# A change to a kernel

A Trainium2 kernel in raw Bass. Each change is traced through the code before it is run; then its result is given, and at the end why.

## The inputs

From the reference program:

~~~python
kernel_name = 'mk_cond_seq_d2_seqx_r2_cb07d2'
~~~

The reference program's inputs, by name, type and shape:

~~~text
x: float32 [32, 128, 512]
cond_2048: float32 [32, 1024]
mask_BxS_ik0: int32 [32, 128]
mask_BxSx1_fk1: float32 [32, 128, 1]
L0_cond_norm_scale: float32 [512]
L0_cond_norm_bias: float32 [512]
L0_cond_Wq: float32 [512, 512]
L0_cond_bq: float32 [512]
L0_cond_Wk: float32 [512, 512]
L0_cond_bk: float32 [512]
L0_cond_Wv: float32 [512, 512]
L0_cond_bv: float32 [512]
L0_cond_film_emb_W: float32 [1024, 1024]
L0_cond_film_emb_b: float32 [1024]
L0_cond_film_norm_scale: float32 [512]
L0_cond_film_norm_bias: float32 [512]
L0_cond_film_out_W: float32 [512, 512]
L0_cond_film_out_b: float32 [512]
L1_cond_ln_w: float32 [512]
L1_cond_ln_b: float32 [512]
L1_cond_Wq: float32 [512, 512]
L1_cond_bq: float32 [512]
L1_cond_Wk: float32 [512, 512]
L1_cond_bk: float32 [512]
L1_cond_Wv: float32 [512, 512]
L1_cond_bv: float32 [512]
L1_cond_W_emb: float32 [1024, 1024]
L1_cond_b_emb: float32 [1024]
L1_cond_ln2_w: float32 [512]
L1_cond_ln2_b: float32 [512]
L1_cond_W_out: float32 [512, 512]
L1_cond_b_out: float32 [512]
~~~

## The kernel

This version passes the check below.

~~~python
from contextlib import ExitStack
import concourse.bass as bass
from concourse import mybir
F32 = mybir.dt.float32
F32R = mybir.dt.float32r
I32 = mybir.dt.int32
ALU = mybir.AluOpType
ACT = mybir.ActivationFunctionType
AX = mybir.AxisListType
P = 128
VECTORS = ["norm_scale", "norm_bias", "bk", "film_scale", "film_bias", "film_b"]
MATS = ["k", "v", "q", "o"]
EPS = 1e-5
BIG = 2.0 ** 127
HUGE = 3.0e38
def build_blocks(nc, x, cond, mask0, mask1, weights, film_w, vec_rows, bias_rows, out):
    B, T, D = x.shape
    E = cond.shape[1]
    C = D // P
    EC = E // P
    NT = 2 * B
    PAIR = 2 * T
    Q = P // 32
    HEAD = [D // 16, D // 8]
    NSTEP = NT
    VROWS = vec_rows.shape[0] // 2
    assert T == P and C == 4 and E == 2 * D
    row_of, at = {}, 0
    for name in VECTORS:
        row_of[name] = at
        at += (2 * D if name == "film_b" else D) // P
    assert at == VROWS
    ctx = ExitStack()
    with ctx:
        def sb(name, shape, dt=F32):
            return ctx.enter_context(nc.sbuf_tensor(name, shape, dt))
        def sem(name):
            return ctx.enter_context(nc.semaphore(name))
        X = sb("X", [P, B, D])
        WH = [sb(f"WH_{m}", [P, C, D], F32R) for m in MATS]
        WL = [sb(f"WL_{m}", [P, C, D], F32R) for m in MATS]
        STAGE = sb("STAGE", [P, C, D])
        XN = sb("XN", [P, 2, 2 * P])
        XF = sb("XF", [P, 2, PAIR])
        XH = [sb(f"XH{n}", [P, C, PAIR], F32R) for n in range(2)]
        XL = [sb(f"XL{n}", [P, C, PAIR], F32R) for n in range(2)]
        SK = [sb(f"SK{n}", [P, C, PAIR]) for n in range(2)]
        SQ = [sb(f"SQ{n}", [P, D]) for n in range(2)]
        VV = sb("VV", [P, 3, D + 16])
        EK = sb("EK", [P, D])
        EQ = sb("EQ", [P, D])
        ATT = sb("ATT", [P, 2, 2 * (P + Q)])
        YN = sb("YN", [P, D])
        Z = sb("Z", [P, D])
        H = sb("H", [P, D])
        HH = sb("HH", [P, D], F32R)
        HL = sb("HL", [P, D], F32R)
        BB = sb("BB", [P, 3, D])
        MB = [sb(f"MB{n}", [P, PAIR]) for n in range(2)]
        ident = sb("ident", [P, P])
        VALID = [sb(f"VALID{l}", [P, B]) for l in range(2)]
        CT = sb("CT", [P, EC, B])
        G = sb("G", [P, C, B])
        U = sb("U", [P, C, B])
        FA = [sb(f"FA{l}", [P, C, B]) for l in range(2)]
        FC = [sb(f"FC{l}", [P, C, B]) for l in range(2)]
        VC = sb("VC", [P, 2 * VROWS])
        CP = sb("CP", [P, D])
        FOLD = sb("FOLD", [P, B])
        half = sb("half", [P, 1])
        RING = 8
        BNX, BNY = sb("BNX", [P, 6]), sb("BNY", [P, 6])
        MVX = sb("MVX", [P, RING, 2])
        RSX = sb("RSX", [P, RING])
        VEX = sb("VEX", [P, 1])
        MVY = sb("MVY", [P, 2])
        RSY = sb("RSY", [P, 1])
        VEY = sb("VEY", [P, 1])
        KM = sb("KM", [P, 2, 2])
        KB = sb("KB", [P, 2, 2])
        QM = sb("QM", [P, D // min(HEAD)])
        AB = sb("AB", [P, C, 32])
        RK = sb("RK", [P, C, 1])
        RQ = sb("RQ", [P, 16])
        ones = EK[:, 0:P]
        VR = H[0:2 * VROWS, 0:P]
        COND = SK[1][0:B, :, :].rearrange("b c n -> b (c n)")
        CTH = [Z[0:B, :], EQ[0:B, :]]
        MI = SQ[1][0:B, 0:T].bitcast(I32)
        MF = SQ[1][0:B, T:2 * T]
        MT = SQ[1][0:B, 2 * T:3 * T]
        STAGES = [STAGE, X[:, 8:12, :], X[:, 12:16, :]] + [STAGE] * 5
        FQ = 2 * D // 4
        FILM0 = X[:, 16:32, :].rearrange("p (k h) n -> p k (h n)", h=2)
        FILM1 = STAGE[:, :, :].rearrange("p c (h n) -> p (c h) n", h=2)
        PS = ctx.enter_context(nc.psum_tensor("PS", [P, 8, 512], F32))
        B_K, B_VO, B_Q, B_XK, B_TQ, B_TY, B_ATT = 0, 1, 2, 3, 4, 5, 6
        XLOADS = [(0, 1), (1, 1), (2, 2), (4, 4), (8, 4), (12, 4), (16, 8), (24, 8)]
        ld_x = [sem(f"ld_x{n}") for n in range(len(XLOADS))]
        ld_w = [sem(f"ld_w{n}") for n in range(4)]
        ld_wc = [[sem(f"ld_w{n}_{c}") for c in range(C)] for n in range(4, 8)]
        low_w = [[sem(f"low_w{n}_{c}") for c in range(C)] for n in range(8)]
        ld_film = [sem(f"ld_film{n}") for n in range(6)]
        ld_vec, ld_mask, ld_cond = sem("ld_vec"), sem("ld_mask"), sem("ld_cond")
        ld_bias = [sem(f"ld_bias{n}") for n in range(6)]
        ld_mb = [sem(f"ld_mb{n}") for n in range(2)]
        st_out = sem("st_out")
        pool_const, pool_x, pool_y = sem("pool_const"), sem("pool_x"), sem("pool_y")
        pool_own, pool_bo = sem("pool_own"), sem("pool_bo")
        pool_mb, pool_q = sem("pool_mb"), sem("pool_q")
        pe_vec, pe_cond, pe_valid, pe_count = sem("pe_vec"), sem("pe_cond"), sem("pe_valid"), sem("pe_count")
        pe_k, pe_v, pe_q, pe_o = sem("pe_k"), sem("pe_v"), sem("pe_q"), sem("pe_o")
        pe_tk, pe_tq, pe_ty, pe_a = sem("pe_tk"), sem("pe_tq"), sem("pe_ty"), sem("pe_a")
        pe_att, pe_y, pe_film = sem("pe_att"), sem("pe_y"), sem("pe_film")
        pe_fold, act_cp = sem("pe_fold"), sem("act_cp")
        act_cond, act_w = sem("act_cond"), sem("act_w")
        act_ek, act_eq, act_z, act_t = sem("act_ek"), sem("act_eq"), sem("act_z"), sem("act_t")
        act_v, act_hh, act_xf, act_xh = sem("act_v"), sem("act_hh"), sem("act_xf"), sem("act_xh")
        dve_v, dve_q = sem("dve_v"), sem("dve_q")
        dve_vec, dve_cond, dve_mask = sem("dve_vec"), sem("dve_cond"), sem("dve_mask")
        dve_ks, dve_qm, dve_stat = sem("dve_ks"), sem("dve_qm"), sem("dve_stat")
        dve_xn, dve_xl, dve_x = sem("dve_xn"), sem("dve_xl"), sem("dve_x")
        dve_att, dve_yr, dve_ystat, dve_yn = sem("dve_att"), sem("dve_yr"), sem("dve_ystat"), sem("dve_yn")
        dve_mask_rows, dve_valid = sem("dve_mask_rows"), sem("dve_valid")
        dve_h, dve_hl, dve_film, dve_own = sem("dve_h"), sem("dve_hl"), sem("dve_film"), sem("dve_own")
        def vec(l, name, c0=0, n=C):
            r = l * VROWS + row_of[name] + c0
            return VC[:, r:r + n]
        def x_load_of(tile):
            return next(n for n, (a, k) in enumerate(XLOADS) if a <= tile < a + k)
        FILM_STEPS = [(0, 0, D), (0, D, D)] + [(1, n * FQ, FQ) for n in range(4)]
        FILM_SLOTS = [1, 2, 6, 9, 12, 15]
        def stats_at(s):
            return [s + 4] if s + 4 < NT else []
        LOW_ON_DVE = [range(C), range(C), [3], [], range(2), range(2, C), range(C), []]
        SPLIT_MID, SPLIT_LATE, SPLIT_END = {31: [4], 32: [6]}, {31: [5]}, {1: [3], 34: [7]}
        LAST_USE = {4: pe_k, 5: pe_v, 6: pe_q, 7: pe_o}
        SLOTS = range(NT)
        t0, t1, t2 = NT - 3, NT - 2, NT - 1
        DRAIN = [("turn", t1), ("attention", t1), ("heads", t1), ("turn_y", t0), ("turn", t2), ("film", t0),
                 ("mix", t1), ("y", t1), ("attention", t2), ("heads", t2), ("h", t0), ("norm_y", t1), ("mix", t2),
                 ("turn_y", t1), ("film", t1), ("h_low", t0), ("output", t0), ("y", t2), ("h", t1), ("norm_y", t2),
                 ("turn_y", t2), ("film", t2), ("h_low", t1), ("output", t1), ("add_x", t0), ("h", t2),
                 ("add_x", t1), ("h_low", t2), ("output", t2), ("add_x", t2)]
        def bank_out(o):
            return {t1: B_K, t2: B_Q}.get(o, B_VO)
        def with_ones(l, i):
            n = HEAD[l] * (D + 16) // D
            return VV[:, i % 3, :].rearrange("p (h n) -> p h n", n=n)[:, :, 0:1 + HEAD[l]]
        def wait_weights(eng, w, c):
            if w >= 4:
                eng.wait_ge(ld_wc[w - 4][c], 16)
            elif c == 0:
                eng.wait_ge(ld_w[w], 16)
        def low_on_pool(w):
            return [c for c in range(C) if c not in LOW_ON_DVE[w]]
        def split_low(eng, w, chunks):
            for c in chunks:
                wait_weights(eng, w, c)
                eng.wait_ge(act_w, C * w + c + 1)
                eng.tensor_tensor(WL[w % 4][:, c, :], STAGES[w][:, c, :], WH[w % 4][:, c, :].bitcast(F32),
                                  ALU.subtract).then_inc(low_w[w][c], 1)
        def load_mask(eng, g):
            l, r = divmod(g, B // 2)
            src = (mask0, mask1)[l].rearrange("(g t) n -> g (t n)", t=2)[r:r + 1]
            dst = MB[g % 2][:, :].bitcast(I32) if l == 0 else MB[g % 2][:, :]
            eng.dma_start(dst, src.partition_broadcast(P)).then_inc(ld_mb[g % 2], 16)
        block = ctx.enter_context(nc.Block())
        @block.sync
        def _(eng):
            def load_x(n):
                a, k = XLOADS[n]
                eng.dma_start(X[:, a:a + k, :], x[a:a + k].rearrange("b t d -> t b d")).then_inc(ld_x[n], 16)
            def load_w(w):
                src = weights[w // 4][w % 4].rearrange("(c p) n -> p c n", p=P)
                if w < 4:
                    eng.dma_start(STAGES[w][:, :, :], src).then_inc(ld_w[w], 16)
                else:
                    for c in range(C):
                        if w > 4:
                            eng.wait_ge(low_w[w - 1][c], 1)
                        eng.dma_start(STAGE[:, c, :], src[:, c, :]).then_inc(ld_wc[w - 4][c], 16)
            def load_film(n):
                l, a, k = FILM_STEPS[n]
                dst = FILM0[:, :, a:a + k] if l == 0 else FILM1
                eng.dma_start(dst, film_w[l].rearrange("(k p) n -> p k n", p=P)[:, :, a:a + k]).then_inc(ld_film[n], 16)
            def wait_split(w):
                for c in range(C):
                    eng.wait_ge(low_w[w][c], 1)
            def load_second_bias(r, used):
                eng.wait_ge(used, B)
                eng.dma_start(BB[:, r, :], bias_rows[3 + r:4 + r].partition_broadcast(P)).then_inc(ld_bias[3 + r], 16)
            def store(b):
                eng.wait_ge(dve_x, B + b + 1)
                eng.dma_start(out[b], X[:, b, :]).then_inc(st_out, 16)
            load_x(0)
            load_x(1)
            load_w(0)
            load_w(1)
            load_w(2)
            load_x(2)
            for r in range(3):
                eng.dma_start(BB[:, r, :], bias_rows[r:r + 1].partition_broadcast(P)).then_inc(ld_bias[r], 16)
            load_film(0)
            load_x(3)
            load_film(1)
            wait_split(0)
            load_w(3)
            wait_split(1)
            load_x(4)
            wait_split(2)
            load_x(5)
            for s in range(1, NT):
                if s % 2 == 0 and s + 2 < NT:
                    eng.wait_ge(dve_ks, s)
                    load_mask(eng, s // 2 + 1)
                if s == 3:
                    eng.wait_ge(pe_film, 2)
                    load_x(6)
                    load_x(7)
                    wait_split(3)
                for n in range(2, 6):
                    if s == FILM_SLOTS[n - 1] + 1:
                        eng.wait_ge(pe_film, n)
                        load_film(n)
                if s == FILM_SLOTS[-1] + 1:
                    eng.wait_ge(pe_film, 6)
                    load_w(4)
                if s == B - 1:
                    load_w(5)
                    load_second_bias(0, dve_v)
                    load_second_bias(2, pool_bo)
                    load_w(6)
                    load_second_bias(1, dve_q)
                    load_w(7)
                if s >= B + 4:
                    store(s - B - 4)
            for b in range(B - 4, B):
                store(b)
            eng.wait_ge(st_out, 16 * B)
        @block.gpsimd
        def _(eng):
            eng.memset(ident[:, :], 0.0).then_inc(pool_own, 1)
            eng.wait_ge(pool_own, 1)
            eng.affine_select(out=ident[:, :], in_=ident[:, :], compare_op=ALU.not_equal, fill=1.0,
                              base=0, pattern=[[-1, P]], channel_multiplier=1).then_inc(pool_const, 1)
            eng.memset(half[:, :], -0.5).then_inc(pool_const, 1)
            eng.memset(ones, 1.0).then_inc(pool_const, 1)
            eng.memset(ATT[:, :, :], 0.0).then_inc(pool_const, 1)
            eng.memset(VV[:, :, :].rearrange("p a (h n) -> p (a h) n", n=HEAD[0] + 1)[:, :, 0:1], 1.0)\
               .then_inc(pool_const, 1)
            eng.wait_ge(pool_const, 2)
            own = [1]
            def root(var, plus, out_):
                eng.tensor_scalar(plus, var, EPS, None, ALU.add).then_inc(pool_own, 1)
                own[0] += 1
                eng.wait_ge(pool_own, own[0])
                return eng.tensor_tensor(out_, plus, half[:, :], ALU.pow)
            def root_x(n):
                eng.wait_ge(dve_stat, n + 1)
                root(MVX[:, n % RING, 1:2], VEX[:, :], RSX[:, n % RING:n % RING + 1]).then_inc(pool_x, 1)
                eng.wait_ge(pool_x, n + 1)
            def root_y(j):
                eng.wait_ge(dve_ystat, j + 1)
                root(MVY[:, 1:2], VEY[:, :], RSY[:, :]).then_inc(pool_y, 1)
                eng.wait_ge(pool_y, j + 1)
            def add_bo(i):
                l, b = divmod(i, B)
                eng.wait_ge(dve_xn, 2 * (i // 2) + 2)
                if b == 0:
                    eng.wait_ge(ld_bias[3 * l + 2], 16)
                eng.tensor_tensor(X[:, b, :], X[:, b, :], BB[:, 2, :], ALU.add).then_inc(pool_bo, 1)
            def queries(i):
                w = HEAD[i // B]
                eng.wait_ge(dve_qm, i + 1)
                sq = SQ[i % 2][:, :].rearrange("p (h n) -> p h n", n=w)
                eng.tensor_tensor(sq, sq, QM[:, 0:D // w].unsqueeze(2).to_broadcast([P, D // w, w]), ALU.subtract)\
                   .then_inc(pool_q, 1)
            def mask_of_keys(g):
                eng.wait_ge(ld_mb[g % 2], 16 * (g // 2 + 1))
                mb = MB[g % 2][:, :]
                if g < B // 2:
                    ins = eng.tensor_scalar(mb, mb.bitcast(I32), 1.0, -BIG, ALU.is_equal, ALU.mult)
                else:
                    ins = eng.tensor_scalar(mb, mb, 1.0, 1.0e6, ALU.subtract, ALU.mult)
                ins.then_inc(pool_mb, 1)
            root_x(0)
            root_x(1)
            mask_of_keys(0)
            split_low(eng, 2, low_on_pool(2))
            root_x(2)
            root_x(3)
            for s in SLOTS:
                for n in stats_at(s):
                    root_x(n)
                if 0 <= s < NT:
                    add_bo(s)
                if s % 2 == 1 and s + 1 < NT:
                    mask_of_keys((s + 1) // 2)
                for w in SPLIT_MID.get(s, []) + SPLIT_LATE.get(s, []):
                    split_low(eng, w, low_on_pool(w))
                if s - 2 >= 0:
                    root_y(s - 2)
                queries(s)
                for w in SPLIT_END.get(s, []):
                    split_low(eng, w, low_on_pool(w))
            root_y(NT - 2)
            root_y(NT - 1)
        @block.scalar
        def _(eng):
            eng.dma_start(VR, vec_rows).then_inc(ld_vec, 16)
            load_mask(eng, 0)
            eng.dma_start(COND, cond).then_inc(ld_cond, 16)
            eng.dma_start(MI, mask0).then_inc(ld_mask, 16)
            eng.dma_start(MF, mask1).then_inc(ld_mask, 16)
            load_mask(eng, 1)
            def split_high(w, chunks=range(C)):
                if w in LAST_USE:
                    eng.wait_ge(LAST_USE[w], B)
                for c in chunks:
                    wait_weights(eng, w, c)
                    eng.activation(WH[w % 4][:, c, :], STAGES[w][:, c, :], ACT.Copy).then_inc(act_w, 1)
            def exp_k(j):
                eng.wait_ge(pe_tk, j + 1)
                eng.wait_ge(pe_att, j)
                eng.activation(EK[:, :], PS[:, B_XK, :], ACT.Exp).then_inc(act_ek, 1)
            def exp_q(j):
                eng.wait_ge(pe_tq, j + 1)
                eng.wait_ge(pe_y, j)
                eng.activation(EQ[:, :], PS[:, B_TQ, :], ACT.Exp).then_inc(act_eq, 1)
            def film(o):
                l, b = divmod(o, B)
                eng.wait_ge(pe_ty, o + 1)
                eng.wait_ge(dve_film, 2 if l == 0 else 6)
                eng.wait_ge(dve_h, o)
                for c in range(C):
                    z = eng.activation(Z[:, c * P:c * P + P], PS[:, B_TY, c * P:c * P + P], ACT.Identity,
                                       bias=FC[l][:, c, b:b + 1], scale=FA[l][:, c, b:b + 1])
                z.then_inc(act_z, 1)
                eng.wait_ge(act_z, o + 1)
                eng.wait_ge(dve_hl, o)
                eng.activation(H[:, :], Z[:, :], ACT.Tanh).then_inc(act_t, 1)
            def values(i):
                l, b = divmod(i, B)
                eng.wait_ge(dve_v, i + 1)
                eng.wait_ge(dve_mask, 1)
                v = with_ones(l, i)[:, :, 1:]
                eng.activation(v, v, ACT.Copy, scale=VALID[l][:, b:b + 1]).then_inc(act_v, 1)
            def conditioning_sums(n):
                k = FILM_STEPS[n][2]
                eng.wait_ge(pe_film, n + 1)
                eng.wait_ge(pe_fold, n)
                eng.activation(CP[:, 0:k], PS[:, B_Q, 0:k], ACT.Copy).then_inc(act_cp, 1)
            def h_high(o):
                eng.wait_ge(dve_h, o + 1)
                eng.wait_ge(pe_o, o)
                eng.activation(HH[:, :], H[:, :], ACT.Copy).then_inc(act_hh, 1)
            def x_turned(m):
                g, p = divmod(m, 2)
                l = g // (B // 2)
                eng.wait_ge(pe_a, m + 1)
                if m == 0:
                    eng.wait_ge(dve_vec, 1)
                eng.wait_ge(dve_xl, m)
                eng.wait_ge(act_xh, m)
                for cc in range(2):
                    f = eng.activation(XF[:, cc, :], PS[:, B_XK, cc * PAIR:(cc + 1) * PAIR], ACT.Identity,
                                       bias=vec(l, "norm_bias", 2 * p + cc, 1),
                                       scale=vec(l, "norm_scale", 2 * p + cc, 1))
                f.then_inc(act_xf, 1)
                eng.wait_ge(act_xf, m + 1)
                if g >= 2:
                    eng.wait_ge(pe_q, 2 * g - 2)
                eng.activation(XH[g % 2][:, 2 * p:2 * p + 2, :], XF[:, :, :], ACT.Copy).then_inc(act_xh, 1)
            x_turned(0)
            split_high(0, range(2))
            x_turned(1)
            split_high(0, range(2, C))
            split_high(1)
            eng.wait_ge(ld_cond, 16)
            for n in range(2):
                eng.activation(CTH[n], COND[:, n * D:n * D + D], ACT.Tanh, scale=0.5).then_inc(act_cond, 1)
            split_high(2)
            for s in SLOTS:
                i, j, o, m = s, s - 2, s - 3, s + 2
                if s in FILM_SLOTS:
                    conditioning_sums(FILM_SLOTS.index(s))
                if 0 <= j < NT:
                    exp_k(j)
                    exp_q(j)
                if 0 <= o < NT:
                    film(o)
                for w in SPLIT_MID.get(s, []):
                    split_high(w)
                if 0 < i < NT:
                    values(i)
                if 0 <= o < NT:
                    h_high(o)
                if m < NSTEP:
                    x_turned(m)
                if s == 0:
                    values(0)
                for w in SPLIT_LATE.get(s, []) + SPLIT_END.get(s, []):
                    split_high(w)
            for stage, n in DRAIN:
                if stage == "turn":
                    exp_k(n)
                    exp_q(n)
                elif stage == "film":
                    film(n)
                elif stage == "h":
                    h_high(n)
        @block.tensor
        def _(eng):
            def bank(b, a=0, n=512):
                return PS[:, b, a:a + n]
            def split_product(dst, left, right, fresh=None):
                for c in range(C):
                    if fresh is not None:
                        eng.wait_ge(low_w[fresh][c], 1)
                    for a, b in ((0, 0), (0, 1), (1, 0)):
                        mm = eng.matmul(dst, left[a](c), right[b](c), start=(c == 0 and a + b == 0),
                                        stop=(c == C - 1 and a == 1))
                return mm
            def keys(i):
                g, p = divmod(i, 2)
                l = i // B
                eng.wait_ge(act_xh, 2 * g + 2)
                eng.wait_ge(dve_xl, 2 * g + 2)
                eng.wait_ge(dve_ks, i)
                xs = [lambda c: XH[g % 2][:, c, :], lambda c: XL[g % 2][:, c, :]]
                for cc in range(2):
                    f = (2 * p + cc) * P
                    ws = [lambda c: WH[0][:, c, f:f + P], lambda c: WL[0][:, c, f:f + P]]
                    dst = bank(B_K, cc * PAIR, PAIR)
                    mm = split_product(dst, ws, xs, fresh=(4 * l if i % B == 0 and cc == 0 else None))
                mm.then_inc(pe_k, 1)
            def project_x(i, mat, dst, done):
                l, g, t = i // B, i // 2, i % 2
                xs = [lambda c: XH[g % 2][:, c, t * T:t * T + T], lambda c: XL[g % 2][:, c, t * T:t * T + T]]
                ws = [lambda c: WH[mat][:, c, :], lambda c: WL[mat][:, c, :]]
                split_product(dst, xs, ws, fresh=(4 * l + mat if i % B == 0 else None)).then_inc(done, 1)
            def values(i):
                eng.wait_ge(dve_v, i)
                if i >= 4:
                    eng.wait_ge(dve_x, i - 3)
                project_x(i, 1, bank(B_VO), pe_v)
            def queries(i):
                eng.wait_ge(dve_q, i)
                eng.wait_ge(act_cp, sum(s <= i for s in FILM_SLOTS))
                project_x(i, 2, bank(B_Q), pe_q)
            def turn_keys(j):
                g, t = divmod(j, 2)
                eng.wait_ge(dve_ks, 2 * g + 2)
                eng.wait_ge(act_xf, min(j + 4, NSTEP))
                for c in range(C):
                    mm = eng.transpose(bank(B_XK, c * P, P), SK[g % 2][:, c, t * T:t * T + T], ident[:, :])
                mm.then_inc(pe_tk, 1)
            def turn_queries(j):
                eng.wait_ge(pool_q, j + 1)
                eng.wait_ge(act_eq, j)
                for c in range(C):
                    mm = eng.transpose(bank(B_TQ, c * P, P), SQ[j % 2][:, c * P:c * P + P], ident[:, :])
                mm.then_inc(pe_tq, 1)
            def turn_y(o):
                eng.wait_ge(dve_yn, o + 1)
                eng.wait_ge(act_z, o)
                eng.wait_ge(dve_film, sum(s < o + 3 for s in FILM_SLOTS))
                for c in range(C):
                    mm = eng.transpose(bank(B_TY, c * P, P), YN[:, c * P:c * P + P], ident[:, :])
                mm.then_inc(pe_ty, 1)
            def attention(j):
                w = HEAD[j // B]
                eng.wait_ge(act_ek, j + 1)
                eng.wait_ge(act_v, j + 1)
                eng.wait_ge(dve_yr, j)
                v = with_ones(j // B, j)
                for c in range(C):
                    for f in range(0, P, w):
                        mm = eng.matmul(PS[f:f + w, B_ATT, c * (w + 1):(c + 1) * (w + 1)],
                                        EK[:, c * P + f:c * P + f + w], v[:, (c * P + f) // w, :],
                                        start=True, stop=True, tile_position=(0, f))
                mm.then_inc(pe_att, 1)
            def mix(j):
                eng.wait_ge(act_eq, j + 1)
                eng.wait_ge(dve_att, j + 1)
                W = P + Q
                for c in range(C):
                    mm = eng.matmul(bank(B_ATT + c // 2, (c % 2) * W, W), EQ[:, c * P:c * P + P],
                                    ATT[:, c // 2, (c % 2) * W:(c % 2 + 1) * W], start=True, stop=True)
                mm.then_inc(pe_y, 1)
            def output(o):
                l = o // B
                eng.wait_ge(act_hh, o + 1)
                eng.wait_ge(dve_hl, o + 1)
                eng.wait_ge(dve_v, min(o + 4, NT))
                if o == NT - 3:
                    eng.wait_ge(dve_x, o)
                hs = [lambda c: HH[:, c * P:c * P + P], lambda c: HL[:, c * P:c * P + P]]
                ws = [lambda c: WH[3][:, c, :], lambda c: WL[3][:, c, :]]
                split_product(bank(bank_out(o)), hs, ws, fresh=(4 * l + 3 if o % B == 0 else None)).then_inc(pe_o, 1)
            def turn_x(m):
                eng.wait_ge(dve_xn, m + 1)
                eng.wait_ge(act_xf, m)
                if m >= 4:
                    eng.wait_ge(act_ek, m - 3)
                for cc in range(2):
                    for t in range(2):
                        mm = eng.transpose(bank(B_XK, cc * PAIR + t * T, T), XN[:, t, cc * P:cc * P + P], ident[:, :])
                mm.then_inc(pe_a, 1)
            def conditioning(n):
                l, a, k = FILM_STEPS[n]
                eng.wait_ge(ld_film[n], 16)
                eng.wait_ge(dve_cond, 2)
                eng.wait_ge(dve_q, FILM_SLOTS[n])
                w = FILM0[:, :, a:a + k] if l == 0 else FILM1
                for c in range(EC):
                    g = c % 4
                    mm = eng.matmul(PS[g * B:(g + 1) * B, B_Q, 0:k], CT[:, c, :], w[:, c, :],
                                    start=(c < 4), stop=(c >= EC - 4), tile_position=(0, g * B))
                mm.then_inc(pe_film, 1)
            def conditioning_fold(n):
                eng.wait_ge(act_cp, n + 1)
                eng.wait_ge(act_z, max(FILM_SLOTS[n] - 2, 0))
                for c in range(FILM_STEPS[n][2] // P):
                    mm = eng.matmul(bank(B_TY, c * B, B), CP[:, c * P:c * P + P], FOLD[:, :], start=True, stop=True)
                mm.then_inc(pe_fold, 1)
            eng.wait_ge(pool_const, 5)
            eng.wait_ge(ld_vec, 16)
            n = 2 * VROWS
            eng.transpose(bank(B_TY, 0, n), VR, ident[0:n, 0:n]).then_inc(pe_vec, 1)
            turn_x(0)
            turn_x(1)
            for s in SLOTS:
                i, j, o, m = s, s - 2, s - 3, s + 2
                if 0 <= i < NT:
                    keys(i)
                if s in FILM_SLOTS:
                    conditioning(FILM_SLOTS.index(s))
                if 0 <= j < NT:
                    turn_keys(j)
                    turn_queries(j)
                if 0 <= o < NT:
                    turn_y(o)
                if 0 <= i < NT:
                    values(i)
                if 0 <= j < NT:
                    attention(j)
                if 1 <= s and m < NSTEP:
                    turn_x(m)
                if s == 0:
                    eng.wait_ge(dve_mask_rows, 1)
                    for l in range(2):
                        mm = eng.transpose(bank(B_TY, (EC + l) * B, B), MT if l == 0 else MF, ident[0:B, 0:B])
                    mm.then_inc(pe_valid, 1)
                if s in FILM_SLOTS:
                    conditioning_fold(FILM_SLOTS.index(s))
                if 0 <= i < NT:
                    queries(i)
                if s == 0:
                    turn_x(m)
                if s == 0:
                    eng.wait_ge(dve_valid, 1)
                    eng.matmul(bank(B_TQ, 0, B), ones, VALID[0][:, :], start=True, stop=True).then_inc(pe_count, 1)
                    eng.wait_ge(dve_cond, 1)
                    for k in range(EC):
                        mm = eng.transpose(bank(B_TY, k * B, B), COND[:, k * P:k * P + P], ident[0:B, 0:B])
                    mm.then_inc(pe_cond, 1)
                if 0 <= j < NT:
                    mix(j)
                if 0 <= o < NT:
                    output(o)
            for stage, n in DRAIN:
                if stage == "turn":
                    turn_keys(n)
                    turn_queries(n)
                elif stage == "attention":
                    attention(n)
                elif stage == "mix":
                    mix(n)
                elif stage == "turn_y":
                    turn_y(n)
                elif stage == "output":
                    output(n)
        @block.vector
        def _(eng):
            own = [0]
            def then(ins):
                own[0] += 1
                ins.then_inc(dve_own, 1)
                eng.wait_ge(dve_own, own[0])
            def stat_x(n):
                if n < B:
                    if n in [a for a, _ in XLOADS]:
                        eng.wait_ge(ld_x[x_load_of(n)], 16)
                else:
                    eng.wait_ge(dve_x, n - B + 1)
                then(eng.bn_stats(BNX[:, :], X[:, n % B, :]))
                if n >= RING:
                    eng.wait_ge(pool_x, n - RING + 1)
                eng.bn_aggr(MVX[:, n % RING, :], BNX[:, :]).then_inc(dve_stat, 1)
                eng.wait_ge(dve_stat, n + 1)
            def norm_x(m):
                g, p = divmod(m, 2)
                eng.wait_ge(pool_x, 2 * g + 2)
                eng.wait_ge(pe_a, m)
                for t in range(2):
                    n = 2 * g + t
                    r = n % RING
                    ins = eng.tensor_scalar(XN[:, t, :], X[:, n % B, 2 * p * P:2 * (p + 1) * P], MVX[:, r, 0:1],
                                            RSX[:, r:r + 1], ALU.subtract, ALU.mult)
                ins.then_inc(dve_xn, 1)
            def x_low(m):
                g, p = divmod(m, 2)
                eng.wait_ge(act_xh, m + 1)
                if g >= 2:
                    eng.wait_ge(pe_q, 2 * g - 2)
                dst = slice(2 * p, 2 * p + 2)
                eng.tensor_tensor(XL[g % 2][:, dst, :], XF[:, :, :], XH[g % 2][:, dst, :].bitcast(F32),
                                  ALU.subtract).then_inc(dve_xl, 1)
            def keys(i):
                l, g, p = i // B, i // 2, i % 2
                eng.wait_ge(pe_k, i + 1)
                eng.wait_ge(pool_mb, g + 1)
                if g >= 2:
                    eng.wait_ge(pe_tk, 2 * g - 2)
                sk = SK[g % 2][:, 2 * p:2 * p + 2, :]
                then(eng.tensor_tensor(sk, PS[:, B_K, :].rearrange("p (c n) -> p c n", c=2),
                                       MB[g % 2][:, :].unsqueeze(1).to_broadcast([P, 2, PAIR]), ALU.add))
                then(eng.tensor_reduce(KM[:, :, :].rearrange("p c t -> p (c t)"),
                                       sk.rearrange("p c (t n) -> p (c t) n", t=2), AX.X, ALU.max))
                bk = vec(l, "bk", 2 * p, 2)
                then(eng.tensor_tensor(KB[:, :, :], KM[:, :, :], bk.unsqueeze(2).to_broadcast([P, 2, 2]), ALU.add))
                for cc in range(2):
                    half_sk = sk[:, cc, :].rearrange("p (t n) -> p t n", t=2)
                    ins = eng.scalar_tensor_tensor(
                        out=half_sk, in0=half_sk, scalar=bk[:, cc:cc + 1],
                        in1=KB[:, cc, :].unsqueeze(2).to_broadcast([P, 2, T]), op0=ALU.add, op1=ALU.subtract)
                ins.then_inc(dve_ks, 1)
            def queries(i):
                w = HEAD[i // B]
                eng.wait_ge(pe_q, i + 1)
                if i % B == 0:
                    eng.wait_ge(ld_bias[3 * (i // B) + 1], 16)
                if i >= 2:
                    eng.wait_ge(pe_tq, i - 1)
                eng.tensor_tensor(SQ[i % 2][:, :], PS[:, B_Q, :], BB[:, 1, :], ALU.add).then_inc(dve_q, 1)
                eng.wait_ge(dve_q, i + 1)
                sq = SQ[i % 2][:, :].rearrange("p (h n) -> p h n", n=w)
                eng.wait_ge(pool_q, i)
                eng.tensor_reduce(QM[:, 0:D // w], sq, AX.X, ALU.max).then_inc(dve_qm, 1)
            def values(i):
                eng.wait_ge(pe_v, i + 1)
                if i % B == 0:
                    eng.wait_ge(ld_bias[3 * (i // B)], 16)
                if i >= 3:
                    eng.wait_ge(pe_att, i - 2)
                w = HEAD[i // B]
                eng.tensor_tensor(with_ones(i // B, i)[:, :, 1:], PS[:, B_VO, :].rearrange("p (h n) -> p h n", n=w),
                                  BB[:, 0, :].rearrange("p (h n) -> p h n", n=w), ALU.add).then_inc(dve_v, 1)
            def heads(j):
                l = j // B
                w = HEAD[l]
                eng.wait_ge(pe_att, j + 1)
                eng.wait_ge(pe_y, j)
                if j == B:
                    for h in range(P // w):
                        ATT_h = ATT[h * w:(h + 1) * w, :, :]
                        eng.memset(ATT_h[:, :, 2 * h:2 * h + 2], 1.0)
                        eng.memset(ATT_h[:, :, 2 * P + Q + 2 * h:2 * P + Q + 2 * h + 2], 1.0)
                ps = PS[:, B_ATT, 0:C * (w + 1)].rearrange("p (c n) -> p c n", c=C)
                then(eng.reciprocal(RK[:, :, :], ps[:, :, 0:1]))
                dst = ATT[:, :, Q:Q + 2 * P].rearrange("p b (c n) -> p b c n", c=2)
                if l == 0:
                    then(eng.tensor_tensor(AB[:, :, :], ps[:, :, 1:], RK[:, :, :].to_broadcast([P, C, w]), ALU.mult))
                for a in range(0, P, w):
                    own_block = dst[a:a + w, :, :, a:a + w]
                    if l == 0:
                        ins = eng.transpose(own_block, AB[a:a + w, :, :].rearrange("p (b c) n -> p b c n", b=2))
                    else:
                        ins = eng.tensor_tensor(own_block,
                                                ps[a:a + w, :, 1:].rearrange("p (b c) n -> p b c n", b=2),
                                                RK[a:a + w, :, :].rearrange("p (b c) n -> p b c n", b=2)
                                                .to_broadcast([w, 2, 2, w]), ALU.mult)
                ins.then_inc(dve_att, 1)
            def mixed(j):
                eng.wait_ge(pe_y, j + 1)
                ps = PS[:, B_ATT:B_ATT + 2, 0:Q]
                sums = bass.AP(tensor=ps.tensor, offset=ps.offset, ap=[ps.ap[0], ps.ap[1], [Q + 2 * P, 2], [1, Q]])
                then(eng.reciprocal(RQ[:, :].rearrange("p (b s q) -> p b s q", b=2, s=2), sums))
                eng.wait_ge(pe_ty, j)
                eng.tensor_tensor(YN[:, :].rearrange("p (b h n) -> p b h n", b=2, n=32),
                                  PS[:, B_ATT:B_ATT + 2, Q:Q + 2 * P].rearrange("p b (h n) -> p b h n", n=32),
                                  RQ[:, :].rearrange("p (b h) -> p b h", b=2).unsqueeze(3).to_broadcast([P, 2, 8, 32]),
                                  ALU.mult).then_inc(dve_yr, 1)
                eng.wait_ge(dve_yr, j + 1)
                then(eng.bn_stats(BNY[:, :], YN[:, :]))
                eng.wait_ge(pool_y, j)
                eng.bn_aggr(MVY[:, :], BNY[:, :]).then_inc(dve_ystat, 1)
            def norm_y(j):
                eng.wait_ge(dve_ystat, j + 1)
                eng.wait_ge(pool_y, j + 1)
                eng.tensor_scalar(YN[:, :], YN[:, :], MVY[:, 0:1], RSY[:, :], ALU.subtract, ALU.mult)\
                   .then_inc(dve_yn, 1)
            def h_mul(o):
                eng.wait_ge(act_t, o + 1)
                eng.scalar_tensor_tensor(out=H[:, :], in0=H[:, :], scalar=1.0, in1=Z[:, :],
                                         op0=ALU.add, op1=ALU.mult).then_inc(dve_h, 1)
            def h_low(o):
                eng.wait_ge(act_hh, o + 1)
                eng.wait_ge(dve_h, o + 1)
                eng.wait_ge(pe_o, o)
                eng.tensor_tensor(HL[:, :], H[:, :], HH[:, :].bitcast(F32), ALU.subtract).then_inc(dve_hl, 1)
            def add_x(o):
                eng.wait_ge(pe_o, o + 1)
                b = o % B
                eng.wait_ge(pool_bo, o + 1)
                eng.tensor_tensor(X[:, b, :], PS[:, bank_out(o), :], X[:, b, :], ALU.add).then_inc(dve_x, 1)
            def conditioning(n):
                l, a, k = FILM_STEPS[n]
                c0, cn = a % D // P, k // P
                eng.wait_ge(pe_fold, n + 1)
                ps = PS[:, B_TY, 0:cn * B].rearrange("p (c b) -> p c b", c=cn)
                here = slice(c0, c0 + cn)
                def wide(v):
                    return v.unsqueeze(2).to_broadcast([P, cn, B])
                if a < D:
                    then(eng.scalar_tensor_tensor(out=G[:, here, :], in0=ps, scalar=1.0,
                                                  in1=wide(vec(l, "film_b", c0, cn)), op0=ALU.add, op1=ALU.add))
                    last = eng.scalar_tensor_tensor(out=FA[l][:, here, :], in0=G[:, here, :], scalar=0.5,
                                                    in1=wide(vec(l, "film_scale", c0, cn)), op0=ALU.mult, op1=ALU.mult)
                else:
                    then(eng.tensor_tensor(U[:, here, :], ps, wide(vec(l, "film_b", C + c0, cn)), ALU.add))
                    then(eng.tensor_tensor(G[:, here, :], G[:, here, :], wide(vec(l, "film_bias", c0, cn)), ALU.mult))
                    then(eng.tensor_tensor(G[:, here, :], G[:, here, :], U[:, here, :], ALU.add))
                    last = eng.tensor_scalar(FC[l][:, here, :], G[:, here, :], 0.5, None, ALU.mult)
                last.then_inc(dve_film, 1)
            def start():
                eng.wait_ge(pool_const, 5)
                for g in range(Q):
                    a, z = 32 * g, 32 * g + 32
                    eng.memset(ATT[a:z, :, g:g + 1], 1.0)
                    eng.memset(ATT[a:z, :, 2 * P + Q + g:2 * P + Q + g + 1], 1.0)
                eng.tensor_reduce(FOLD[:, :], ident[:, :].rearrange("p (g b) -> p b g", b=B), AX.X, ALU.add)
            def start_masks():
                eng.wait_ge(ld_mask, 32)
                eng.tensor_scalar(MT, MI, 1.0, None, ALU.not_equal).then_inc(dve_mask_rows, 1)
            def start_valid():
                eng.wait_ge(pe_valid, 1)
                eng.tensor_copy(VALID[1][:, :], PS[:, B_TY, (EC + 1) * B:(EC + 2) * B])
                eng.tensor_copy(VALID[0][:, :], PS[:, B_TY, EC * B:(EC + 1) * B]).then_inc(dve_valid, 1)
            def start_cond():
                eng.wait_ge(act_cond, 2)
                for n in range(2):
                    half_c = COND[:, n * D:n * D + D]
                    ins = eng.scalar_tensor_tensor(out=half_c, in0=CTH[n], scalar=1.0, in1=half_c,
                                                   op0=ALU.add, op1=ALU.mult)
                ins.then_inc(dve_cond, 1)
            def start_count():
                eng.wait_ge(pe_count, 1)
                u = U[:, 0, :]
                then(eng.tensor_scalar(u, PS[:, B_TQ, 0:B], 0.0, HUGE, ALU.is_equal, ALU.mult))
                then(eng.tensor_scalar(u, u, HUGE, 0.0, ALU.mult, ALU.mult))
                eng.wait_ge(dve_valid, 1)
                eng.tensor_tensor(VALID[0][:, :], VALID[0][:, :], u, ALU.add).then_inc(dve_mask, 1)
                eng.wait_ge(pe_cond, 1)
                eng.tensor_scalar(CT[:, :, :], PS[:, B_TY, 0:EC * B].rearrange("p (k b) -> p k b", k=EC), 0.5, None,
                                  ALU.mult).then_inc(dve_cond, 1)
            start()
            stat_x(0)
            stat_x(1)
            eng.wait_ge(pe_vec, 1)
            eng.tensor_copy(VC[:, :], PS[:, B_TY, 0:2 * VROWS]).then_inc(dve_vec, 1)
            norm_x(0)
            norm_x(1)
            x_low(0)
            split_low(eng, 0, range(2))
            x_low(1)
            split_low(eng, 0, range(2, C))
            start_masks()
            split_low(eng, 1, LOW_ON_DVE[1])
            stat_x(2)
            stat_x(3)
            start_cond()
            for s in SLOTS:
                i, j, o, m = s, s - 2, s - 3, s + 2
                if 0 < s and m < NSTEP:
                    norm_x(m)
                if 0 <= i < NT:
                    keys(i)
                if s == 0:
                    split_low(eng, 2, LOW_ON_DVE[2])
                    values(i)
                    norm_x(m)
                    start_valid()
                    start_count()
                for n in stats_at(s):
                    stat_x(n)
                if 0 <= o < NT:
                    h_mul(o)
                for w in SPLIT_MID.get(s, []):
                    split_low(eng, w, LOW_ON_DVE[w])
                if 1 <= i < NT:
                    values(i)
                if 0 <= j < NT:
                    heads(j)
                if 0 <= o < NT:
                    h_low(o)
                if 0 < s and m < NSTEP:
                    x_low(m)
                if s in FILM_SLOTS:
                    conditioning(FILM_SLOTS.index(s))
                if 0 <= j < NT:
                    mixed(j)
                if 0 <= i < NT:
                    queries(i)
                for w in SPLIT_LATE.get(s, []):
                    split_low(eng, w, LOW_ON_DVE[w])
                if s == 0:
                    x_low(m)
                if 0 <= o < NT:
                    add_x(o)
                if 0 <= j < NT:
                    norm_y(j)
                for w in SPLIT_END.get(s, []):
                    split_low(eng, w, LOW_ON_DVE[w])
            for stage, n in DRAIN:
                if stage == "heads":
                    heads(n)
                elif stage == "y":
                    mixed(n)
                elif stage == "norm_y":
                    norm_y(n)
                elif stage == "h":
                    h_mul(n)
                elif stage == "h_low":
                    h_low(n)
                elif stage == "add_x":
                    add_x(n)
def kernel(**inputs):
    import numpy as np
    import concourse.bacc as bacc
    from concourse.bass_utils import run_bass_kernel_spmd
    a = {k: np.asarray(v) for k, v in inputs.items()}
    n0, n1 = "L0_cond_", "L1_cond_"
    names = [
        dict(norm_scale="norm_scale", norm_bias="norm_bias", bk="bk", film_scale="film_norm_scale",
             film_bias="film_norm_bias", film_b="film_emb_b", bv="bv", bq="bq", bo="film_out_b",
             k="Wk", v="Wv", q="Wq", o="film_out_W", film="film_emb_W"),
        dict(norm_scale="ln_w", norm_bias="ln_b", bk="bk", film_scale="ln2_w", film_bias="ln2_b",
             film_b="b_emb", bv="bv", bq="bq", bo="b_out", k="Wk", v="Wv", q="Wq", o="W_out", film="W_emb"),
    ]
    got = [{k: a[p + v] for k, v in n.items()} for p, n in zip((n0, n1), names)]
    arrays = {
        "x": a["x"], "cond": a["cond_2048"],
        "mask0": a["mask_BxS_ik0"], "mask1": a["mask_BxSx1_fk1"].reshape(a["mask_BxS_ik0"].shape),
        "vec_rows": np.concatenate([g[v] for g in got for v in VECTORS]).reshape(-1, P),
        "bias_rows": np.stack([g[v] for g in got for v in ("bv", "bq", "bo")]),
    }
    for l, g in enumerate(got):
        for m in MATS:
            arrays[f"w{m}{l}"] = g[m]
        arrays[f"film{l}"] = g["film"]
    nc = bacc.Bacc("TRN2", target_bir_lowering=False, num_devices=1)
    arrays = {f"in_{k}": np.ascontiguousarray(v) for k, v in arrays.items()}
    ap = {k[3:]: nc.dram_tensor(k, v.shape, mybir.dt.from_np(v.dtype), kind="ExternalInput").ap()
          for k, v in arrays.items()}
    out = nc.dram_tensor("out_x", a["x"].shape, F32, kind="ExternalOutput").ap()
    build_blocks(nc, ap["x"], ap["cond"], ap["mask0"], ap["mask1"],
                 [[ap[f"w{m}{l}"] for m in MATS] for l in range(2)], [ap["film0"], ap["film1"]],
                 ap["vec_rows"], ap["bias_rows"], out)
    r = run_bass_kernel_spmd(nc, [arrays], core_ids=[0])
    return r.results[0]["out_x"]
~~~

## The check

Each version is built for the chip and then run in the instruction-level simulator with its race detector on. The run must end, and the outputs must be finite and agree with the reference within bounds. A version can fail by a data race, a semaphore race, a deadlock, NaN or inf, wrong values, a read of memory that it has not written, or a refusal by the build. The simulator fills memory that was never written with NaN and refuses most reads of bytes that still belong to an earlier tile.

## Change 1, to the kernel above

~~~diff
--- before.py
+++ after.py
@@ -94,7 +94,7 @@
         FILM0 = X[:, 16:32, :].rearrange("p (k h) n -> p k (h n)", h=2)
         FILM1 = STAGE[:, :, :].rearrange("p c (h n) -> p (c h) n", h=2)
         PS = ctx.enter_context(nc.psum_tensor("PS", [P, 8, 512], F32))
-        B_K, B_VO, B_Q, B_XK, B_TQ, B_TY, B_ATT = 0, 1, 2, 3, 4, 5, 6
+        B_K, B_V, B_Q, B_XK, B_TQ, B_TY, B_ATT = 0, 1, 2, 3, 4, 5, 6
         XLOADS = [(0, 1), (1, 1), (2, 2), (4, 4), (8, 4), (12, 4), (16, 8), (24, 8)]
         ld_x = [sem(f"ld_x{n}") for n in range(len(XLOADS))]
         ld_w = [sem(f"ld_w{n}") for n in range(4)]
@@ -143,7 +143,7 @@
                  ("turn_y", t2), ("film", t2), ("h_low", t1), ("output", t1), ("add_x", t0), ("h", t2),
                  ("add_x", t1), ("h_low", t2), ("output", t2), ("add_x", t2)]
         def bank_out(o):
-            return {t1: B_K, t2: B_Q}.get(o, B_VO)
+            return {t0: B_V, t1: B_K, t2: B_Q}.get(o, B_TY)
         def with_ones(l, i):
             n = HEAD[l] * (D + 16) // D
             return VV[:, i % 3, :].rearrange("p (h n) -> p h n", n=n)[:, :, 0:1 + HEAD[l]]
@@ -442,13 +442,25 @@
                 split_product(dst, xs, ws, fresh=(4 * l + mat if i % B == 0 else None)).then_inc(done, 1)
             def values(i):
                 eng.wait_ge(dve_v, i)
-                if i >= 4:
-                    eng.wait_ge(dve_x, i - 3)
-                project_x(i, 1, bank(B_VO), pe_v)
+                project_x(i, 1, bank(B_V), pe_v)
             def queries(i):
                 eng.wait_ge(dve_q, i)
                 eng.wait_ge(act_cp, sum(s <= i for s in FILM_SLOTS))
                 project_x(i, 2, bank(B_Q), pe_q)
+            def values_and_queries(i):
+                g, t = i // 2, i % 2
+                eng.wait_ge(dve_v, i)
+                eng.wait_ge(dve_q, i)
+                eng.wait_ge(act_cp, sum(s <= i for s in FILM_SLOTS))
+                xs = [XH[g % 2], XL[g % 2]]
+                for c in range(C):
+                    for a, b in ((0, 0), (0, 1), (1, 0)):
+                        left = xs[a][:, c, t * T:t * T + T]
+                        first, last = c == 0 and a + b == 0, c == C - 1 and a == 1
+                        mv = eng.matmul(bank(B_V), left, (WH, WL)[b][1][:, c, :], start=first, stop=last)
+                        mq = eng.matmul(bank(B_Q), left, (WH, WL)[b][2][:, c, :], start=first, stop=last)
+                mv.then_inc(pe_v, 1)
+                mq.then_inc(pe_q, 1)
             def turn_keys(j):
                 g, t = divmod(j, 2)
                 eng.wait_ge(dve_ks, 2 * g + 2)
@@ -465,6 +477,8 @@
             def turn_y(o):
                 eng.wait_ge(dve_yn, o + 1)
                 eng.wait_ge(act_z, o)
+                if o >= 1:
+                    eng.wait_ge(dve_x, o)
                 eng.wait_ge(dve_film, sum(s < o + 3 for s in FILM_SLOTS))
                 for c in range(C):
                     mm = eng.transpose(bank(B_TY, c * P, P), YN[:, c * P:c * P + P], ident[:, :])
@@ -493,9 +507,12 @@
                 l = o // B
                 eng.wait_ge(act_hh, o + 1)
                 eng.wait_ge(dve_hl, o + 1)
-                eng.wait_ge(dve_v, min(o + 4, NT))
-                if o == NT - 3:
-                    eng.wait_ge(dve_x, o)
+                if bank_out(o) == B_TY:
+                    eng.wait_ge(act_z, o + 1)
+                    eng.wait_ge(dve_film, sum(s <= o + 3 for s in FILM_SLOTS))
+                else:
+                    eng.wait_ge(dve_v, NT)
+                    eng.wait_ge(dve_q, NT)
                 hs = [lambda c: HH[:, c * P:c * P + P], lambda c: HL[:, c * P:c * P + P]]
                 ws = [lambda c: WH[3][:, c, :], lambda c: WL[3][:, c, :]]
                 split_product(bank(bank_out(o)), hs, ws, fresh=(4 * l + 3 if o % B == 0 else None)).then_inc(pe_o, 1)
@@ -533,19 +550,18 @@
             turn_x(1)
             for s in SLOTS:
                 i, j, o, m = s, s - 2, s - 3, s + 2
-                if 0 <= i < NT:
-                    keys(i)
-                if s in FILM_SLOTS:
-                    conditioning(FILM_SLOTS.index(s))
                 if 0 <= j < NT:
                     turn_keys(j)
                     turn_queries(j)
+                keys(i)
+                if s in FILM_SLOTS:
+                    conditioning(FILM_SLOTS.index(s))
                 if 0 <= o < NT:
                     turn_y(o)
-                if 0 <= i < NT:
-                    values(i)
                 if 0 <= j < NT:
                     attention(j)
+                if i % B == 0:
+                    values(i)
                 if 1 <= s and m < NSTEP:
                     turn_x(m)
                 if s == 0:
@@ -555,8 +571,10 @@
                     mm.then_inc(pe_valid, 1)
                 if s in FILM_SLOTS:
                     conditioning_fold(FILM_SLOTS.index(s))
-                if 0 <= i < NT:
+                if i % B == 0:
                     queries(i)
+                else:
+                    values_and_queries(i)
                 if s == 0:
                     turn_x(m)
                 if s == 0:
@@ -656,7 +674,7 @@
                 if i >= 3:
                     eng.wait_ge(pe_att, i - 2)
                 w = HEAD[i // B]
-                eng.tensor_tensor(with_ones(i // B, i)[:, :, 1:], PS[:, B_VO, :].rearrange("p (h n) -> p h n", n=w),
+                eng.tensor_tensor(with_ones(i // B, i)[:, :, 1:], PS[:, B_V, :].rearrange("p (h n) -> p h n", n=w),
                                   BB[:, 0, :].rearrange("p (h n) -> p h n", n=w), ALU.add).then_inc(dve_v, 1)
             def heads(j):
                 l = j // B
@@ -786,38 +804,36 @@
                 i, j, o, m = s, s - 2, s - 3, s + 2
                 if 0 < s and m < NSTEP:
                     norm_x(m)
-                if 0 <= i < NT:
-                    keys(i)
+                keys(i)
                 if s == 0:
                     split_low(eng, 2, LOW_ON_DVE[2])
                     values(i)
                     norm_x(m)
                     start_valid()
                     start_count()
+                if 0 <= j < NT:
+                    heads(j)
                 for n in stats_at(s):
                     stat_x(n)
                 if 0 <= o < NT:
                     h_mul(o)
                 for w in SPLIT_MID.get(s, []):
                     split_low(eng, w, LOW_ON_DVE[w])
-                if 1 <= i < NT:
-                    values(i)
-                if 0 <= j < NT:
-                    heads(j)
+                if 0 < s and m < NSTEP:
+                    x_low(m)
                 if 0 <= o < NT:
                     h_low(o)
-                if 0 < s and m < NSTEP:
-                    x_low(m)
                 if s in FILM_SLOTS:
                     conditioning(FILM_SLOTS.index(s))
-                if 0 <= j < NT:
-                    mixed(j)
-                if 0 <= i < NT:
-                    queries(i)
+                if i >= 1:
+                    values(i)
+                queries(i)
                 for w in SPLIT_LATE.get(s, []):
                     split_low(eng, w, LOW_ON_DVE[w])
                 if s == 0:
                     x_low(m)
+                if 0 <= j < NT:
+                    mixed(j)
                 if 0 <= o < NT:
                     add_x(o)
                 if 0 <= j < NT:
~~~

### Trace

1. The hunks in diff order.
 - PSUM names: `B_VO` becomes `B_V`, still bank 0.
 - `bank_out`: t0, t1 and t2 go to banks 0, 1 and 2. Every other o goes to `B_TY`, bank 5, instead of bank 0.
 - PE `values` loses its `dve_x` wait. The new `values_and_queries` interleaves matmuls into banks 0 and 2, then increments `pe_v` and `pe_q`.
 - PE `turn_y` gains a wait on `dve_x >= o`.
 - PE `output` waits on `act_z` and `dve_film` when it writes bank 5, else on `dve_v` and `dve_q` at NT.
 - PE loop: `turn_keys` and `turn_queries` move ahead of `keys`. Separate `values`/`queries` remain only at i % B == 0.
 - DVE `values` reads `B_V`.
 - DVE loop: `heads` moves up, `x_low` and `h_low` come before `values`, and `mixed` comes after `queries`.
 - No hunk lies inside the `@block.scalar` function, so the ACT order is the old one.

2. Sizes. `tile_position=(0, g * B)` and FOLD over P/B groups fit B = 32, so NT = 64 and t0, t1, t2 = 61, 62, 63. C = 4, and there are 2 steps `m` per pair of tiles, so NSTEP = 64.

3. Names. `B_VO` stood in `bank_out`, PE `values` and DVE `values`. All three are rewritten, so no stale name remains. `(WH, WL)[b][1]` is `WH[1]` or `WL[1]`, F32R tiles as before, and `left` is F32R. Legal operands, each output exactly 512 fp32 in one bank.

4. Bank sharing in `values_and_queries`. Could the two interleaved groups clear each other's bits? The Trainium skill's PSUM page says a starting matmul clears bits only over its own 2 KiB bank on the quadrants written. The groups are in banks 0 and 2, so they are independent. `mv` is followed by `mq` on PE, and matmuls complete in program order; each increment rides on its own last matmul. This closes.

5. Fresh weights for mat 1 and 2. At i = 0 and 32 the old `project_x` path waits `low_w` per chunk, and later i reuse those waits on the same queue. Tile 1 in the merged form therefore reads weights already waited for. For XH/XL, `keys(i)` waits `act_xh` and `dve_xl` to 2g + 2 before it, on the same engine.

6. Bank 5 sharing in the steady state. `output(o)` writes it after `act_z >= o + 1`, so ACT's `film(o)` has read it. `add_x(o)` then reads it and `turn_y(o + 1)` waits `dve_x >= o + 1`. With a film slot, `conditioning_fold(n)` at s waits `act_z >= s - 2` but not `dve_x`, yet `turn_y(s - 3)` precedes it on PE and waits `dve_x >= s - 3`, so the previous output in the bank has been read; `act_z >= s - 2` covers film(s - 3). `output` then waits `dve_film` up to and including that slot. Ordering closes there.

7. DVE order against ACT order, first trips. For s = 0:
 - DVE runs keys(0), the split, `values(0)`, norm_x(2), start_valid, start_count, stat_x(4), queries(0), then `x_low(2)`.
 - ACT runs `x_turned(2)`, then `values(0)` under `if s == 0`.
 - `x_turned(2)` needs `pe_a >= 3`, from `turn_x(2)` after `queries(0)` on PE, which needs norm_x(2), earlier on DVE than anything ACT gives at this trip.
 - `act_xh` reaches 3, `dve_v` is 1 and `dve_xl` reaches 3. Trip 0 completes.

8. Trip s = 1: i = 1, j = -1, o = -2, m = 3. Question: does DVE still produce `dve_v = 2` before it needs something ACT gives later?
 - DVE: `norm_x(3)`, `keys(1)`, no heads, `stat_x(5)`, `SPLIT_MID` empty. Then `if 0 < s and m < NSTEP: x_low(m)`, that is `x_low(3)`, whose first wait is `eng.wait_ge(act_xh, m + 1)`: 4.
 - Only after it come `conditioning(0)` and `values(1)`, whose instruction does `.then_inc(dve_v, 1)` to 2.
 - ACT: `conditioning_sums(0)`, then `if 0 < i < NT: values(i)`, so `values(1)`, with `eng.wait_ge(dve_v, i + 1)`: 2. Only after it comes `x_turned(3)`, whose last activation does `.then_inc(act_xh, 1)` to 4.

9. Other sources of those counts. `act_xh` is incremented only in `x_turned`; at this point `x_turned(0)`, `(1)` and `(2)` give 3. `dve_v` is incremented only in DVE `values`; only tile 0 has run, so it is 1. DVE sits at `act_xh >= 4` with `act_xh` = 3, and ACT sits at `dve_v >= 2` with `dve_v` = 1. Each wait precedes its partner's increment on an in-order stream. The old order placed `values(i)` ahead of `x_low(m)`, so the loop is new to this change.

10. Can ACT get to this point? `conditioning_sums(0)` waits `pe_film >= 1`. PE trip 1 runs `keys(1)` (`dve_xl >= 2`, `act_xh >= 2`, `dve_ks >= 1`), then `conditioning(0)` with `ld_film[0]`, `dve_cond >= 2`, `dve_q >= 1`. All arrive, so ACT passes and stops at `values(1)`. PE itself goes on through `turn_x(3)`, `conditioning_fold(0)` and `values_and_queries(1)` (`dve_v >= 1`, `dve_q >= 1`, `act_cp >= 1`), then stops at `keys(2)`, which waits `act_xh >= 4`. Nothing there can release either engine.

11. A race ahead of the stall? Up to trip 1 the order on PE and DVE equals the old one apart from the merged projection into banks 0 and 2. Tile 0's readers of those banks are waited for by `dve_v` and `dve_q`, and bank 2's film sums by `act_cp`. `conditioning_fold(0)` writes bank 5 after `dve_cond >= 2`, which follows the last startup read. No earlier fault appears.

12. Weighing. The bank moves, bit clears and bank 5 guards close. The cycle between DVE `x_low(3)` and ACT `values(1)` is met on every schedule at s = 1, before any output is stored. A later, similar cycle would arise through `h_low(o)` waiting on `act_hh`, but it is never reached. The forecast is a hang.

Verdict before the run: it deadlocks (chance of passing: 2 in 100).

### Result

The version deadlocked.

~~~text
DeadlockException: Deadlock detected!
simulate(): machine quiescent with 19 timeline(s) still parked — deadlock:
  Core 0: DVE waits for ACT, ACT waits for DVE.
  Core 0: DVE is stuck at I-11093 (TensorTensor, kernel.py:637): act_xh (Sem211) is 3 and must be >= 4. ACT I-1331 (Activa
~~~

## Trying a fix

Steps 8 and 9 hold: DVE's I-11093, at `act_xh` 3 needing 4, is `x_low(3)`; ACT's cut half is likely `values(1)`. ACT must scale values last. The drain hides the same slip: `turn_y(t1)` wants `dve_x` 62 before `output(t0)`, though bank 5 needs only 61.

~~~diff
--- before.py
+++ after.py
@@ -393,12 +393,9 @@
                 for w in SPLIT_MID.get(s, []):
                     split_high(w)
-                if 0 < i < NT:
-                    values(i)
                 if 0 <= o < NT:
                     h_high(o)
                 if m < NSTEP:
                     x_turned(m)
-                if s == 0:
-                    values(0)
+                values(i)
                 for w in SPLIT_LATE.get(s, []) + SPLIT_END.get(s, []):
                     split_high(w)
@@ -479,5 +476,5 @@
                 eng.wait_ge(act_z, o)
                 if o >= 1:
-                    eng.wait_ge(dve_x, o)
+                    eng.wait_ge(dve_x, min(o, t0))
                 eng.wait_ge(dve_film, sum(s < o + 3 for s in FILM_SLOTS))
                 for c in range(C):
~~~

ACT now gives `act_hh` and `act_xh` before it asks for `dve_v`, matching DVE; `attention` needs the scaled values only two trips later. The bound of 61 still covers `add_x(60)`, the last reader of an output in bank 5, and lets the drain run on. The remaining risk is a race or a cycle around the weight change at trips 31 to 34, which the stall at trip 1 kept unseen; traced, those waits close. Chance of passing: 88 in 100.

The patched version passed the check.

The pass confirms that the loop and the drain run to the end with the new DVE order, the merged projection and bank 5 kept. The patch cures and adds no wait; ACT's scaling moves closer to `attention`. No run tested the `min(o, t0)` hunk alone, nor was the patched version run on a chip. "ACT must scale values last" is too strong: `SPLIT_LATE` and `SPLIT_END` still follow, and DVE `values` ahead of `x_low` would break this cycle too.

## Why change 1 failed

The rule comes from the code: two in-order streams hang when each waits for an increment behind the other's wait. DVE's old order, `values` ahead of `x_low`, kept them apart. In the drain, one stream may not wait on what its own later call enables; `turn_y` had no `dve_x` wait before. A chip would hang too: the Trainium skill's page on debugging hangs lists unsatisfiable semaphore waits as a cause.

The trace in hindsight. The forecast was right by the right cause, which steps 8 and 9 reached.

Steps 1, 4 and 11 are false in their bank numbers: the assignment makes `B_K` bank 0 and `B_V` bank 1, as `B_VO` was, so t0 goes to bank 1, t1 to bank 0, and the merged groups use banks 1 and 2. Those are still two different banks, so step 4's conclusion stands.

Step 10 is false in "then stops at `keys(2)`". At s = 2 PE calls `turn_keys(0)` first, which waits for `act_xf` at min(4, 64) = 4 while it is 3; PE stops there.

Step 11 is false in "the order on PE and DVE equals the old one" if trip 1 is included: `x_low(3)` now precedes DVE `values(1)`.

Step 12 is false in "bank 5 guards close". Step 6 tested only the loop; the wait in `turn_y(62)` is a second deadlock in the drain, found from the code and not shown by a run alone. The step's `act_hh` cycle is real in the failing version and absent from the patched version, where `h_high(o)` comes before ACT `values(i)`.

To carry over. When calls are reordered on one engine's in-order stream, check each moved wait against the partner engine's unchanged order, and follow every newly added wait through the separate drain list as well as the main loop.
